# A change to a kernel

A Trainium2 kernel in Tile for eight cores. Each change is traced through the code before it is run; then its result is given, and at the end why.

## The inputs

From the reference program:

~~~python
kernel_name = 'mk_seq_preln_d1_jaxref_r4_cf9b87'
~~~

The reference program's inputs, by name, type and shape, before any split over the cores:

~~~text
L0_attn_input_tensor: bfloat16 [4, 1024, 256]
L0_attn_ln_gamma: bfloat16 [256]
L0_attn_ln_beta: bfloat16 [256]
L0_attn_W_in: bfloat16 [256, 1160]
L0_attn_b_in: bfloat16 [1160]
L0_attn_A_log: bfloat16 [8]
L0_attn_D_skip: bfloat16 [8]
L0_attn_dt_bias: bfloat16 [8]
L0_attn_W_out: bfloat16 [512, 256]
L0_attn_b_out: bfloat16 [256]
L0_ffn_Wr: bfloat16 [8, 256]
L0_ffn_br: bfloat16 [8]
L0_ffn_Wl1: bfloat16 [8, 256, 1024]
L0_ffn_bl1: bfloat16 [8, 1024]
L0_ffn_Wl2: bfloat16 [8, 512, 256]
L0_ffn_bl2: bfloat16 [8, 256]
L0_ffn_biases_N: bfloat16 [8]
~~~

## The kernel

This version passes the check below.

~~~python
import concourse.bass as bass
from concourse import mybir
F32 = mybir.dt.float32
BF = mybir.dt.bfloat16
ACT = mybir.ActivationFunctionType
OP = mybir.AluOpType
EPS = 1e-5
NT = 4
ORDERED = {mybir.EngineType.PE, mybir.EngineType.Activation, mybir.EngineType.DVE, mybir.EngineType.Pool}
def input_shard_spec():
    return {"L0_attn_input_tensor": (("core_a", "core_b"), "hbm", None)}
def kernel(tc, ins, outs):
    nc = tc.nc
    V, S, G, PE = nc.vector, nc.scalar, nc.gpsimd, nc.tensor
    out = outs[0]
    x = ins["L0_attn_input_tensor"]
    W_in, W_out = ins["L0_attn_W_in"], ins["L0_attn_W_out"]
    Wl1, Wl2 = ins["L0_ffn_Wl1"], ins["L0_ffn_Wl2"]
    with (
        tc.sbuf_pool(name="const", bufs=1) as cp,
        tc.sbuf_pool(name="work", bufs=2) as wp,
        tc.psum_pool(name="ps", bufs=1) as pp,
    ):
        pid = nc.vector.partition_id()
        def ps_t():
            return pp.tile([128, 1024], BF, tag="pt", name="pt", bufs=2)
        def ps_m(shape=(128, 512)):
            return pp.tile(list(shape), F32, tag="mm", name="mm", bufs=6)
        x_sb = cp.tile([128, NT, 256], BF, name="x_sb")
        xv = x[:, :, :].rearrange("b (c p) d -> p (b c) d", p=128)
        nc.sync.dma_start(out=x_sb[:, 0:2, :], in_=xv[:, 0:2, :])
        nc.scalar.dma_start(out=x_sb[:, 2:4, :], in_=xv[:, 2:4, :])
        w_in = cp.tile([128, 2, 1160], BF, name="w_in")
        w_inv = W_in[:, :].rearrange("(k p) n -> p k n", p=128)
        nc.scalar.dma_start(out=w_in[:, :, 512:1160], in_=w_inv[:, :, 512:1160])
        vec = cp.tile([4, 128], BF, name="vec")
        nc.sync.dma_start(out=vec[0:2, :], in_=ins["L0_attn_ln_gamma"][:].rearrange("(k p) -> k p", p=128))
        nc.sync.dma_start(out=vec[2:4, :], in_=ins["L0_attn_ln_beta"][:].rearrange("(k p) -> k p", p=128))
        srow = cp.tile([1, 32], BF, name="srow")
        nc.sync.dma_start(out=srow[:, 0:8], in_=ins["L0_attn_A_log"][:].unsqueeze(0))
        nc.sync.dma_start(out=srow[:, 8:16], in_=ins["L0_attn_D_skip"][:].unsqueeze(0))
        ones = cp.tile([128, 512], BF, name="ones")
        V.memset(ones[:], 1.0)
        o128 = ones[:, 0:128]
        mhalf = cp.tile([128, 4], F32, name="mhalf")
        V.memset(mhalf[:], -0.5)
        one1 = cp.tile([128, 1], F32, name="one1")
        V.memset(one1[:], 0.0)
        brow = cp.tile([128, 1160], BF, name="brow")
        V.memset(brow[:], 0.0)
        nc.sync.dma_start(out=brow[0:1, :], in_=ins["L0_attn_b_in"][:].unsqueeze(0))
        nc.sync.dma_start(out=brow[1:2, 1152:1160], in_=ins["L0_attn_dt_bias"][:].unsqueeze(0))
        w_cc = cp.tile([128, 2, 128], BF, name="w_cc")
        b_cc = cp.tile([128, 128], BF, name="b_cc")
        V.memset(b_cc[:], 0.0)
        for g in range(2):
            nc.sync.dma_start(out=w_cc[:, :, g * 64 : (g + 1) * 64], in_=w_inv[:, :, 1088:1152])
            nc.sync.dma_start(out=b_cc[0:1, g * 64 : (g + 1) * 64], in_=ins["L0_attn_b_in"][1088:1152].unsqueeze(0))
        nc.sync.dma_start(out=w_in[:, :, 0:512], in_=w_inv[:, :, 0:512])
        w_out = cp.tile([128, 4, 256], BF, name="w_out")
        nc.sync.dma_start(out=w_out[:], in_=W_out[:, :].rearrange("(k p) n -> p k n", p=128))
        bl2 = cp.tile([128, 8, 256], BF, name="bl2")
        nc.sync.dma_start(out=bl2[:].rearrange("p e d -> p (e d)"),
                          in_=ins["L0_ffn_bl2"][:, :].rearrange("e d -> (e d)").partition_broadcast(128))
        wl1 = cp.tile([128, 8, 2, 1024], BF, name="wl1")
        wl2 = cp.tile([128, 8, 4, 256], BF, name="wl2")
        def load_experts(q):
            nc.sync.dma_start(
                out=wl1[:, 2 * q : 2 * q + 2, :, :],
                in_=Wl1[2 * q : 2 * q + 2, :, :].rearrange("e (k p) n -> p e k n", p=128),
            )
            nc.sync.dma_start(
                out=wl2[:, 2 * q : 2 * q + 2, :, :],
                in_=Wl2[2 * q : 2 * q + 2, :, :].rearrange("e (k p) n -> p e k n", p=128),
            )
        vec2 = cp.tile([64, 128], BF, name="vec2")
        wr = cp.tile([8, 256], BF, name="wr")
        bo = cp.tile([128, 272], BF, name="bo")
        V.memset(bo[:], 0.0)
        nc.sync.dma_start(out=bo[0:1, 0:256], in_=ins["L0_attn_b_out"][:].unsqueeze(0))
        nc.sync.dma_start(out=bo[0:1, 256:264], in_=ins["L0_ffn_br"][:].unsqueeze(0))
        nc.sync.dma_start(out=bo[0:1, 264:272], in_=ins["L0_ffn_br"][:].unsqueeze(0))
        nc.sync.dma_start(out=bo[1:2, 264:272], in_=ins["L0_ffn_biases_N"][:].unsqueeze(0))
        nc.sync.dma_start(out=wr[:], in_=ins["L0_ffn_Wr"][:, :])
        nc.sync.dma_start(out=vec2[:, :], in_=ins["L0_ffn_bl1"][:, :].rearrange("e (m p) -> (e m) p", p=128))
        load_experts(0)
        ident = cp.tile([128, 128], BF, name="ident")
        triU = cp.tile([128, 128], BF, name="triU")
        triS = cp.tile([128, 128], BF, name="triS")
        m1 = cp.tile([128, 128], BF, name="m1")
        triX = cp.tile([128, 128, 8], BF, name="triX")
        iotaX = cp.tile([128, 64, 8], BF, name="iotaX")
        flags = cp.tile([128, 2], F32, name="flags")
        V.memset(flags[:, 0:1], 0.0)
        V.memset(flags[:, 1:2], 1.0)
        st = cp.tile([128, NT, 6], F32, name="st")
        mv = cp.tile([128, NT, 2], F32, name="mv")
        rv = cp.tile([128, NT], F32, name="rv")
        u = cp.tile([128, NT, 256], BF, name="u")
        nT = cp.tile([128, 2, 512], BF, name="nT")
        vcol = cp.tile([128, 4], F32, name="vcol")
        bc = cp.tile([128, 16], F32, name="bc")
        eA = cp.tile([128, 8], F32, name="eA")
        D_bc = cp.tile([128, 8], BF, name="D_bc")
        dmy = cp.tile([128, 1], F32, name="dmy")
        dt = cp.tile([128, NT, 8], F32, name="dt")
        a = cp.tile([128, NT, 8], BF, name="a")
        ecs = cp.tile([128, 152], F32, name="ecs")
        dtw = cp.tile([128, 2, NT, 8], F32, name="dtw")
        xwF = cp.tile([128, NT, 8, 64], BF, name="xwF")
        DI = cp.tile([128, 8, 128], BF, name="DI")
        xs = cp.tile([128, NT, 8, 64], BF, name="xs")
        xw = cp.tile([128, 3, 8, 64], BF, name="xw")
        dtx = cp.tile([128, NT, 8, 64], BF, name="dtx")
        Bt = cp.tile([128, NT, 64], BF, name="Bt")
        BT = cp.tile([64, 512], BF, name="BT")
        CT = cp.tile([128, 512], BF, name="CT")
        dec = cp.tile([128, NT, 4], F32, name="dec")
        pdec = cp.tile([128, NT, 4], F32, name="pdec")
        H = cp.tile([128, 3, 256], F32, name="H")
        hp = cp.tile([128, 256], BF, name="hp")
        hb = cp.tile([128, NT, 256], BF, name="hb")
        Fb = cp.tile([128, 256], BF, name="Fb")
        aU = cp.tile([128, NT, 128, 8], BF, name="aU")
        M = cp.tile([128, NT, 8, 128], BF, name="M")
        sz = cp.tile([128, NT, 512], BF, name="sz")
        r1 = cp.tile([128, NT], F32, name="r1")
        nm1 = cp.tile([128, NT], F32, name="nm1")
        base = cp.tile([128, NT, 256], F32, name="base")
        every = cp.tile([128, 8, 256], BF, name="every")
        vcol2 = cp.tile([128, 64], F32, name="vcol2")
        wrT = cp.tile([128, 2, 16], BF, name="wrT")
        x1 = cp.tile([128, NT, 256], F32, name="x1")
        n2 = cp.tile([128, NT, 256], BF, name="n2")
        x2 = cp.tile([128, NT, 256], BF, name="x2")
        s2 = cp.tile([128, NT, 6], F32, name="s2")
        m2 = cp.tile([128, NT, 2], F32, name="m2")
        def spin(n, w=512):
            pw = ps_m()
            for _ in range(n):
                PE.matmul(pw[:, 0:w], lhsT=o128, rhs=ones[:, 0:w], start=True, stop=True)
        def tok(k, c):
            return nT[:, k, c * 128 : (c + 1) * 128]
        def proj(dst, c, lo, hi):
            PE.matmul(dst, lhsT=tok(0, c), rhs=w_in[:, 0, lo:hi], start=True, stop=False)
            PE.matmul(dst, lhsT=tok(1, c), rhs=w_in[:, 1, lo:hi], start=False, stop=False)
            PE.matmul(dst, lhsT=o128, rhs=brow[:, lo:hi], start=False, stop=True)
        def rows(t):
            return t.rearrange("p h d -> p (h d)")
        with tc.manual_schedule(engines=ORDERED):
            G.iota(iotaX[:], pattern=[[1, 64], [0, 8]], base=-256, channel_multiplier=0,
                   allow_small_or_imprecise_dtypes=True)
            G.affine_select(out=ident[:], in_=o128, compare_op=OP.is_equal, fill=0.0, base=0,
                            pattern=[[-1, 128]], channel_multiplier=1)
            G.affine_select(out=triU[:], in_=o128, compare_op=OP.is_ge, fill=0.0, base=0,
                            pattern=[[1, 128]], channel_multiplier=-1)
            G.affine_select(out=m1[:], in_=o128, compare_op=OP.is_gt, fill=0.0, base=0,
                            pattern=[[-1, 128]], channel_multiplier=1)
            S.activation(out=dmy[:], in_=one1[:], func=ACT.Exp)
            for c in range(NT):
                V.bn_stats(out=st[:, c, :], in_=x_sb[:, c, :])
                if c % 2:
                    V.bn_aggr(out=mv[:, c - 1, :], in_=st[:, c - 1, :])
                    V.bn_aggr(out=mv[:, c, :], in_=st[:, c, :])
                    hs = slice(c - 1, c + 1)
                    V.tensor_scalar(out=rv[:, hs], in0=mv[:, hs, 1], scalar1=1.0 + EPS, scalar2=EPS * EPS,
                                    op0=OP.mult, op1=OP.add)
                    G.tensor_tensor(out=rv[:, hs], in0=rv[:, hs], in1=mhalf[:, 0:2], op=OP.pow)
            spin(6)
            pb = ps_m()
            PE.matmul(pb[:, 0:16], lhsT=ones[0:1, 0:128], rhs=srow[:, 0:16], start=True, stop=True)
            pt = ps_t()
            PE.transpose(pt[:, 0:4], vec[:, :], ident[0:4, 0:4])
            V.tensor_copy(out=vcol[:], in_=pt[:, 0:4])
            V.tensor_copy(out=bc[:], in_=pb[:, 0:16])
            V.tensor_copy(out=D_bc[:], in_=pb[:, 8:16])
            V.tensor_scalar(out=r1[:], in0=mv[:, :, 1], scalar1=EPS, scalar2=None, op0=OP.add)
            S.activation(out=eA[:], in_=bc[:, 0:8], func=ACT.Exp)
            S.activation(out=dmy[:], in_=eA[:, 0:1], func=ACT.Softplus)
            G.tensor_copy(out=triX[:], in_=triU[:].unsqueeze(2).to_broadcast([128, 128, 8]))
            G.tensor_tensor(out=r1[:], in0=r1[:], in1=mhalf[:], op=OP.pow)
            G.tensor_tensor(out=DI[:], in0=ident[:].unsqueeze(1).to_broadcast([128, 8, 128]),
                            in1=D_bc[:].unsqueeze(2).to_broadcast([128, 8, 128]), op=OP.mult)
            G.affine_select(out=triS[:], in_=o128, compare_op=OP.is_gt, fill=0.0, base=0,
                            pattern=[[1, 128]], channel_multiplier=-1)
            for hf in range(2):
                pt = ps_t()
                ptv = pt[:].rearrange("p (k t) -> p k t", k=2)
                for c in (2 * hf, 2 * hf + 1):
                    V.tensor_scalar(out=u[:, c, :], in0=x_sb[:, c, :], scalar1=mv[:, c, 0:1],
                                    scalar2=rv[:, c : c + 1], op0=OP.subtract, op1=OP.mult)
                for c in range(2):
                    for k in range(2):
                        PE.transpose(ptv[:, k, c * 128 : (c + 1) * 128],
                                     u[:, 2 * hf + c, k * 128 : (k + 1) * 128], ident[:])
                V.tensor_scalar(out=nT[:, 0, hf * 256 : (hf + 1) * 256], in0=ptv[:, 0, 0:256],
                                scalar1=vcol[:, 0:1], scalar2=vcol[:, 2:3], op0=OP.mult, op1=OP.add)
                S.activation(out=nT[:, 1, hf * 256 : (hf + 1) * 256], in_=ptv[:, 1, 0:256], func=ACT.Identity,
                             scale=vcol[:, 1:2], bias=vcol[:, 3:4])
                if hf == 0:
                    spin(3)
            px = {}
            def x_proj(c):
                px[c] = ps_m()
                proj(px[c][:], c, 512, 1024)
            pdt = ps_m()
            for c in (0, 1):
                proj(pdt[:, c * 8 : c * 8 + 8], c, 1152, 1160)
            x_proj(0)
            for c in (2, 3):
                proj(pdt[:, c * 8 : c * 8 + 8], c, 1152, 1160)
            S.activation(out=dt[:].rearrange("p c h -> p (c h)"), in_=pdt[:, 0:32], func=ACT.Softplus)
            V.scalar_tensor_tensor(out=a[:], in0=dt[:], scalar=-1.0, in1=eA[:].unsqueeze(1).to_broadcast([128, NT, 8]),
                                   op0=OP.mult, op1=OP.mult)
            x_proj(1)
            pBt = ps_m()
            for c in range(2):
                proj(pBt[:, c * 64 : (c + 1) * 64], c, 1024, 1088)
            pcs = ps_m()
            av = a[:].rearrange("p c h -> p (c h)")
            PE.matmul(pcs[:, 96:128], lhsT=m1[:], rhs=av, start=True, stop=False)
            for d in (1, 2, 3):
                PE.matmul(pcs[:, 96 : 128 - 8 * d], lhsT=o128, rhs=av[:, 8 * d : 32], start=False, stop=(d == 3))
            PE.matmul(pcs[:, 0:32], lhsT=triU[:], rhs=av, start=True, stop=True)
            PE.matmul(pcs[:, 32:64], lhsT=m1[:], rhs=av, start=True, stop=True)
            PE.matmul(pcs[:, 64:96], lhsT=o128, rhs=av, start=True, stop=True)
            for d in (1, 2, 3):
                PE.matmul(pcs[:, 120 + 8 * d : 152], lhsT=o128, rhs=av[:, 0 : 32 - 8 * d], start=(d == 1),
                          stop=(d == 3))
            S.activation(out=ecs[:], in_=pcs[:, 0:152], func=ACT.Exp)
            def ec(b, c):
                return ecs[:, 32 * b + 8 * c : 32 * b + 8 * c + 8]
            def a_tri(q, c):
                q.tensor_tensor(out=aU[:, c], in0=triX[:], in1=a[:, c, :].unsqueeze(1).to_broadcast([128, 128, 8]),
                                op=OP.mult)
            a_tri(V, 0)
            a_tri(G, 3)
            for b, k in ((0, 3), (1, 1)):
                V.tensor_tensor(out=rows(dtw[:, b]), in0=rows(dt[:]), in1=ecs[:, 32 * k : 32 * k + 32], op=OP.mult)
            for c in (2, 3):
                proj(pBt[:, c * 64 : (c + 1) * 64], c, 1024, 1088)
            S.copy(out=rows(Bt[:]), in_=pBt[:, 0:256])
            for c in range(NT):
                if c >= 2:
                    x_proj(c)
                V.tensor_tensor(out=xwF[:, c], in0=px[c][:].rearrange("p (h d) -> p h d", h=8),
                                in1=dtw[:, 0, c, :].unsqueeze(2).to_broadcast([128, 8, 64]), op=OP.mult)
                S.copy(out=rows(xs[:, c]), in_=px[c][:])
                if c < 3:
                    G.tensor_tensor(out=xw[:, c], in0=xs[:, c],
                                    in1=dtw[:, 1, c, :].unsqueeze(2).to_broadcast([128, 8, 64]), op=OP.mult)
            pF = ps_m()
            def final_state(c):
                for g in range(2):
                    PE.matmul(pF[64 * g : 64 * g + 64, 0:256], lhsT=Bt[:, c, :],
                              rhs=rows(xwF[:, c, 4 * g : 4 * g + 4, :]), start=(c == 0), stop=(c == 3))
            final_state(0)
            final_state(1)
            pB = ps_m()
            for k in range(2):
                PE.matmul(pB[0:64, :], lhsT=w_in[:, k, 1024:1088], rhs=nT[:, k, :], start=(k == 0), stop=False)
            PE.matmul(pB[0:64, :], lhsT=brow[:, 1024:1088], rhs=ones[:], start=False, stop=True)
            final_state(2)
            final_state(3)
            S.copy(out=Fb[:], in_=pF[:, 0:256])
            S.copy(out=BT[:], in_=pB[0:64, :])
            V.tensor_copy(out=dec[0:64], in_=ecs[0:64, 64:96].rearrange("p (c h) -> p c h", h=8)[:, :, 0:4])
            V.tensor_copy(out=dec[64:128], in_=ecs[64:128, 64:96].rearrange("p (c h) -> p c h", h=8)[:, :, 4:8])
            a_tri(V, 1)
            for e in (2, 4, 6):
                V.tensor_copy(out=wl1[0:1, e, 0, 0:1], in_=Fb[0:1, 0:1])
                V.tensor_copy(out=wl2[0:1, e, 0, 0:1], in_=Fb[0:1, 0:1])
            for q in (1, 2, 3):
                load_experts(q)
            pC = ps_m()
            for k in range(2):
                PE.matmul(pC[:], lhsT=w_cc[:, k, :], rhs=nT[:, k, :], start=(k == 0), stop=False)
            PE.matmul(pC[:], lhsT=b_cc[:], rhs=ones[:], start=False, stop=True)
            S.copy(out=CT[:], in_=pC[:])
            with tc.collective(replica_groups=[list(range(8))], shared_outs=[every[:]], sems=1) as cc:
                (recv,) = cc.sems
                inc = cc.remote_dma_broadcast_einops(every[:], Fb[:], remote_sem=recv, repeat="R p f -> S p R f")
                for c in range(NT):
                    G.tensor_tensor(out=dtx[:, c], in0=xs[:, c],
                                    in1=dt[:, c, :].unsqueeze(2).to_broadcast([128, 8, 64]), op=OP.mult)
                for c in (1, 2, 3):
                    for g in range(2):
                        ps = slice(64 * g, 64 * g + 64)
                        G.tensor_copy(out=pdec[ps, c], in_=ecs[ps, 120 + 8 * c + 4 * g : 124 + 8 * c + 4 * g])
                cc.wait_inc(recv, inc, acquire=[every[:]])
            def decay(c):
                cs = slice(c * 128, (c + 1) * 128)
                L = wp.tile([128, 8, 128], BF, name="L")
                for g in range(2):
                    pD = ps_m()
                    PE.matmul(pD[:], lhsT=m1[:], rhs=aU[:, c, 64 * g : 64 * g + 64, :].rearrange("p t h -> p (t h)"),
                              start=True, stop=True)
                    S.activation(out=L[:, :, 64 * g : 64 * g + 64], in_=pD[:].rearrange("p (t h) -> p h t", h=8),
                                 func=ACT.Exp)
                pG = ps_m()
                PE.matmul(pG[:, 0:128], lhsT=BT[:, cs], rhs=CT[0:64, cs], start=True, stop=True)
                Gm = wp.tile([128, 128], BF, name="Gm")
                V.tensor_tensor(out=Gm[:], in0=pG[:, 0:128], in1=triU[:], op=OP.mult)
                V.tensor_tensor(out=M[:, c, :, :], in0=L[:], in1=Gm[:].unsqueeze(1).to_broadcast([128, 8, 128]),
                                op=OP.mult)
            def h4(t):
                return t.rearrange("p (h d) -> p h d", h=4)
            def state(c):
                pS = ps_m()
                for g in range(2):
                    PE.matmul(pS[64 * g : 64 * g + 64, 0:256], lhsT=Bt[:, c, :],
                              rhs=rows(xw[:, c, 4 * g : 4 * g + 4, :]), start=True, stop=True)
                if c == 0:
                    V.tensor_copy(out=H[:, 0, :], in_=pS[:, 0:256])
                else:
                    t = wp.tile([128, 4, 64], F32, name="ht", bufs=3)
                    V.tensor_tensor(out=t[:], in0=h4(H[:, c - 1, :]),
                                    in1=dec[:, c, :].unsqueeze(2).to_broadcast([128, 4, 64]), op=OP.mult)
                    V.tensor_tensor(out=H[:, c, :], in0=rows(t[:]), in1=pS[:, 0:256], op=OP.add)
            a_tri(V, 2)
            decay(0)
            state(0)
            decay(1)
            state(1)
            decay(2)
            state(2)
            decay(3)
            pt = ps_t()
            PE.transpose(pt[:, 0:64], vec2[:, :], ident[0:64, 0:64])
            for k in range(2):
                PE.transpose(pt[:, 64 + k * 8 : 72 + k * 8], wr[:, k * 128 : (k + 1) * 128], ident[0:8, 0:8])
            V.tensor_copy(out=vcol2[:], in_=pt[:, 0:64])
            V.tensor_copy(out=wrT[:].rearrange("p k (b e) -> p k b e", b=2),
                          in_=pt[:, 64:80].rearrange("p (k e) -> p k e", k=2).unsqueeze(2).to_broadcast([128, 2, 2, 8]))
            V.scalar_tensor_tensor(out=nm1[:], in0=mv[:, :, 0], scalar=-1.0, in1=r1[:], op0=OP.mult, op1=OP.mult)
            V.tensor_scalar(out=r1[:], in0=r1[:], scalar1=1.0, scalar2=None, op0=OP.add)
            for c in range(NT):
                pz = ps_m()
                proj(pz[:], c, 0, 512)
                S.activation(out=sz[:, c, :], in_=pz[:], func=ACT.Silu)
            half = nc.vector.snap(pid % 2)
            slot = nc.vector.snap(pid // 2)
            V.tensor_scalar(out=hp[:].unsqueeze(1),
                            in0=every[:].rearrange("p (b z) f -> p b z f", z=2)[:, bass.ds(slot, 1), 0, :],
                            scalar1=flags[:, bass.ds(half, 1)], scalar2=None, op0=OP.mult)
            hts = {}
            for c in (1, 2, 3):
                hts[c] = wp.tile([128, 4, 64], F32, name="ht", bufs=3)
                G.tensor_tensor(out=hts[c][:], in0=h4(hp[:]),
                                in1=pdec[:, c, :].unsqueeze(2).to_broadcast([128, 4, 64]), op=OP.mult)
            def make_hb(c):
                V.tensor_tensor(out=hb[:, c, :], in0=rows(hts[c][:]), in1=H[:, c - 1, :], op=OP.add)
            tis, py, ygs, yTs = {}, {}, {}, {}
            def inter(c):
                cs = slice(c * 128, (c + 1) * 128)
                pI = [ps_m(), ps_m()]
                tis[c] = wp.tile([128, 8, 64], BF, name="ti")
                for g in range(2):
                    ps = slice(64 * g, 64 * g + 64)
                    st_in = hb[ps, c, :] if c else hp[ps, :]
                    PE.matmul(pI[g][:, 0:256], lhsT=CT[ps, cs], rhs=st_in, start=True, stop=True)
                for g in range(2):
                    V.tensor_tensor(out=tis[c][:, 4 * g : 4 * g + 4, :], in0=h4(pI[g][:, 0:256]),
                                    in1=ec(0, c)[:, 4 * g : 4 * g + 4].unsqueeze(2).to_broadcast([128, 4, 64]),
                                    op=OP.mult)
            def y_in(c):
                py[c] = ps_m()
                for h in range(8):
                    PE.matmul(py[c][:, h * 64 : (h + 1) * 64], lhsT=DI[:, h, :], rhs=xs[:, c, h, :], start=(h == 0),
                              stop=False)
                for h in range(8):
                    PE.matmul(py[c][:, h * 64 : (h + 1) * 64], lhsT=M[:, c, h, :], rhs=dtx[:, c, h, :], start=False,
                              stop=False)
            def y_out(c):
                PE.matmul(py[c][:], lhsT=ident[:], rhs=rows(tis[c][:]), start=False, stop=True)
                ygs[c] = wp.tile([128, 512], BF, name="yg")
                V.tensor_tensor(out=ygs[c][:], in0=py[c][:], in1=sz[:, c, :], op=OP.mult)
            def t_stage(c):
                pt = ps_t()
                for k in range(4):
                    PE.transpose(pt[:, k * 128 : (k + 1) * 128], ygs[c][:, k * 128 : (k + 1) * 128], ident[:])
                yTs[c] = wp.tile([128, 4, 128], BF, name="yT")
                S.copy(out=yTs[c][:].rearrange("p k t -> p (k t)"), in_=pt[:, 0:512])
            def base_of(c):
                S.activation(out=base[:, c, :], in_=x_sb[:, c, :], func=ACT.Identity, scale=r1[:, c : c + 1],
                             bias=nm1[:, c : c + 1])
            def o_stage(c):
                po = ps_m()
                for k in range(4):
                    PE.matmul(po[:, 0:256], lhsT=yTs[c][:, k, :], rhs=w_out[:, k, :], start=(k == 0), stop=False)
                PE.matmul(po[:, 0:256], lhsT=o128, rhs=bo[:, 0:256], start=False, stop=True)
                V.tensor_tensor(out=x1[:, c, :], in0=po[:, 0:256], in1=base[:, c, :], op=OP.add)
                V.bn_stats(out=s2[:, c, :], in_=x1[:, c, :])
            R = {0: {}, 1: {}}
            def r_stats(hf):
                r = R[hf]
                for c in (2 * hf, 2 * hf + 1):
                    V.bn_aggr(out=m2[:, c, :], in_=s2[:, c, :])
                r["rs"] = wp.tile([128, 2], F32, name="rs")
                V.tensor_scalar(out=r["rs"][:], in0=m2[:, 2 * hf : 2 * hf + 2, 1], scalar1=EPS, scalar2=None, op0=OP.add)
                G.tensor_tensor(out=r["rs"][:], in0=r["rs"][:], in1=mhalf[:, 0:2], op=OP.pow)
            def r_norm(hf):
                r = R[hf]
                n2T = r["n2T"] = wp.tile([128, 2, 256], BF, name="n2T")
                pt = ps_t()
                for i in range(2):
                    c = 2 * hf + i
                    V.tensor_scalar(out=n2[:, c, :], in0=x1[:, c, :], scalar1=m2[:, c, 0:1],
                                    scalar2=r["rs"][:, i : i + 1], op0=OP.subtract, op1=OP.mult)
                    for k in range(2):
                        PE.transpose(pt[:, k * 256 + i * 128 : k * 256 + (i + 1) * 128],
                                     n2[:, c, k * 128 : (k + 1) * 128], ident[:])
                V.tensor_copy(out=n2T[:, 0, :], in_=pt[:, 0:256])
                S.copy(out=n2T[:, 1, :], in_=pt[:, 256:512])
            def r_top(hf):
                r = R[hf]
                pr = r["pr"] = ps_m()
                for i in range(2):
                    o = pr[:, i * 16 : i * 16 + 16]
                    PE.matmul(o, lhsT=o128, rhs=bo[:, 256:272], start=True, stop=False)
                    for k in range(2):
                        PE.matmul(o, lhsT=r["n2T"][:, k, i * 128 : (i + 1) * 128], rhs=wrT[:, k, :], start=False,
                                  stop=(k == 1))
                mx = wp.tile([128, 2, 8], F32, name="mx")
                mk = r["mk"] = wp.tile([128, 2, 8], BF, name="mk")
                for i in range(2):
                    V.max(out=mx[:, i, :], in_=pr[:, i * 16 + 8 : i * 16 + 16])
                V.tensor_tensor(out=mk[:], in0=pr[:, 0:32].rearrange("p (i b e) -> p i b e", i=2, b=2)[:, :, 1, :],
                                in1=mx[:, :, 1:2].to_broadcast([128, 2, 8]), op=OP.is_ge)
            def r_slots(hf):
                r = R[hf]
                pk = ps_m()
                PE.matmul(pk[:, 0:16], lhsT=triS[:], rhs=rows(r["mk"][:]), start=True, stop=True)
                pos = wp.tile([128, 2, 8], BF, name="pos")
                V.scalar_tensor_tensor(out=rows(pos[:]), in0=rows(r["mk"][:]), scalar=-256.0, in1=pk[:, 0:16],
                                       op0=OP.mult, op1=OP.add)
                P = r["P"] = wp.tile([128, 2, 64, 8], BF, name="P")
                for i in range(2):
                    V.tensor_tensor(out=P[:, i], in0=iotaX[:],
                                    in1=pos[:, i, :].unsqueeze(1).to_broadcast([128, 64, 8]), op=OP.is_equal)
            def r_gates(hf):
                r = R[hf]
                ms = wp.tile([128, 2, 8], F32, name="ms")
                sS = wp.tile([128, 2], F32, name="sS")
                th = wp.tile([128, 2, 8], F32, name="th")
                for i in range(2):
                    sc = r["pr"][:, i * 16 : i * 16 + 8]
                    V.scalar_tensor_tensor(out=ms[:, i, :], in0=sc, scalar=-0.5, in1=r["mk"][:, i, :], op0=OP.mult,
                                           op1=OP.mult, accum_out=sS[:, i : i + 1])
                    S.activation(out=th[:, i, :], in_=sc, func=ACT.Tanh, bias=sS[:, i : i + 1])
                r["ew"] = wp.tile([128, 2, 8], BF, name="ew")
                V.tensor_scalar(out=r["ew"][:], in0=th[:], scalar1=0.5, scalar2=0.5, op0=OP.mult, op1=OP.add)
            def r_gather(hf):
                r = R[hf]
                xg = r["xg"] = wp.tile([128, 8, 2, 2, 64], BF, name="xg")
                for i in range(2):
                    c = 2 * hf + i
                    for k in range(2):
                        pg = ps_m()
                        PE.matmul(pg[:], lhsT=n2[:, c, k * 128 : (k + 1) * 128], rhs=rows(r["P"][:, i]), start=True,
                                  stop=True)
                        src = pg[:].rearrange("p (c e) -> p e c", e=8)
                        if k:
                            S.copy(out=xg[:, :, k, i, :], in_=src)
                        else:
                            V.tensor_copy(out=xg[:, :, k, i, :], in_=src)
            def r_scatter(hf):
                r = R[hf]
                Pw = wp.tile([128, 2, 64, 8], BF, name="Pw")
                PT = r["PT"] = wp.tile([128, 8, 128], BF, name="PT")
                pt = ps_t()
                for i in range(2):
                    V.tensor_tensor(out=Pw[:, i], in0=r["P"][:, i],
                                    in1=r["ew"][:, i, :].unsqueeze(1).to_broadcast([128, 64, 8]), op=OP.mult)
                    for e in range(8):
                        PE.transpose(pt[64 * i : 64 * i + 64, e * 128 : (e + 1) * 128], Pw[:, i, :, e], ident[:])
                S.copy(out=PT[:].rearrange("p e t -> p (e t)"), in_=pt[:])
            def experts(hf, hooks):
                xg, PT = R[hf]["xg"], None
                acc = [ps_m(), ps_m()]
                ys = [None] * 8
                def up(e):
                    xe = xg[:, e].rearrange("p k i c -> p k (i c)")
                    pa, pb = ps_m(), ps_m()
                    for m in range(4):
                        for k in range(2):
                            PE.matmul(pa[:, m * 128 : (m + 1) * 128], lhsT=wl1[:, e, k, m * 128 : (m + 1) * 128],
                                      rhs=xe[:, k, :], start=(k == 0), stop=(k == 1))
                    for m in range(4):
                        for k in range(2):
                            PE.matmul(pb[:, m * 128 : (m + 1) * 128],
                                      lhsT=wl1[:, e, k, 512 + m * 128 : 512 + (m + 1) * 128],
                                      rhs=xe[:, k, :], start=(k == 0), stop=(k == 1))
                    hT = wp.tile([128, 4, 128], BF, name="hT")
                    for m in range(4):
                        sa = wp.tile([128, 128], BF, name="sa", bufs=4)
                        j = e * 8 + m
                        S.activation(out=sa[:], in_=pa[:, m * 128 : (m + 1) * 128], func=ACT.Silu,
                                     bias=vcol2[:, j : j + 1])
                        V.scalar_tensor_tensor(out=hT[:, m, :], in0=pb[:, m * 128 : (m + 1) * 128],
                                               scalar=vcol2[:, j + 4 : j + 5], in1=sa[:], op0=OP.add, op1=OP.mult)
                    return hT
                def down(e, hT):
                    p = ps_m()
                    for m in range(4):
                        PE.matmul(p[:, 0:256], lhsT=hT[:, m, :], rhs=wl2[:, e, m, :], start=(m == 0), stop=(m == 3))
                    ys[e] = wp.tile([128, 256], BF, name="ys", bufs=3)
                    V.tensor_tensor(out=ys[e][:], in0=p[:, 0:256], in1=bl2[:, e, :], op=OP.add)
                def scat(e):
                    for i in range(2):
                        ps = slice(64 * i, 64 * i + 64)
                        PE.matmul(acc[i][:, 0:256], lhsT=R[hf]["PT"][ps, e, :], rhs=ys[e][ps, :], start=(e == 0), stop=(e == 7))
                hTs = {}
                for step in range(8 + 2):
                    if step < 8:
                        hTs[step] = up(step)
                    if step in hooks:
                        hooks[step]()
                    if 1 <= step < 9:
                        down(step - 1, hTs.pop(step - 1))
                    if step >= 2:
                        scat(step - 2)
                for i in range(2):
                    c = 2 * hf + i
                    V.tensor_tensor(out=x2[:, c, :], in0=acc[i][:, 0:256], in1=x1[:, c, :], op=OP.add)
            ov = out[:, :, :].rearrange("b s d -> (b s) d").rearrange("(r c p) d -> p r c d", r=8, p=128)
            def send(hf):
                ga = cp.tile([128, 8, 512], BF, name=f"ga{hf}")
                with tc.collective(replica_groups=[list(range(8))], shared_outs=[ga[:]], sems=1) as cc:
                    (recv,) = cc.sems
                    inc = cc.remote_dma_broadcast_einops(
                        ga[:], x2[:, 2 * hf : 2 * hf + 2, :].rearrange("p c d -> p (c d)"), remote_sem=recv,
                        repeat="R p f -> S p R f")
                    cc.wait_inc(recv, inc, acquire=[ga[:]])
                gv = ga[:].rearrange("p r (c d) -> p r c d", c=2)
                for i in range(2):
                    q = nc.sync if i else nc.scalar
                    q.dma_start(out=ov[:, :, 2 * hf + i], in_=gv[:, :, i])
            make_hb(1)
            inter(0)
            y_in(0)
            inter(1)
            y_out(0)
            make_hb(2)
            y_in(1)
            t_stage(0)
            base_of(0)
            y_out(1)
            o_stage(0)
            t_stage(1)
            base_of(1)
            inter(2)
            o_stage(1)
            r_stats(0)
            y_in(2)
            make_hb(3)
            y_out(2)
            r_norm(0)
            t_stage(2)
            base_of(2)
            inter(3)
            y_in(3)
            r_top(0)
            y_out(3)
            r_slots(0)
            o_stage(2)
            r_gather(0)
            t_stage(3)
            base_of(3)
            r_gates(0)
            r_scatter(0)
            o_stage(3)
            r_stats(1)
            hooks = {0: lambda: r_norm(1), 1: lambda: r_top(1), 2: lambda: r_slots(1), 3: lambda: r_gates(1),
                     4: lambda: r_scatter(1), 7: lambda: r_gather(1)}
            experts(0, hooks)
            send(0)
            experts(1, {})
            send(1)
~~~

## The check

Each version is built for the chip and then run in the instruction-level simulator with its race detector on. The run must end, and the outputs must be finite and agree with the reference within bounds. A version can fail by a data race, a semaphore race, a deadlock, NaN or inf, wrong values, a read of memory that it has not written, or a refusal by the build. The simulator fills memory that was never written with NaN and refuses most reads of bytes that still belong to an earlier tile. Tile gives a tile its slot at its first write; tiles of one tag take their slots in the order in which the code first writes them, while other ready work may be reordered; a deadlock over slots is found when the kernel is built.

## Change 1, to the kernel above

~~~diff
--- before.py
+++ after.py
@@ -21,7 +21,6 @@
         tc.sbuf_pool(name="work", bufs=2) as wp,
         tc.psum_pool(name="ps", bufs=1) as pp,
     ):
-        pid = nc.vector.partition_id()
         def ps_t():
             return pp.tile([128, 1024], BF, tag="pt", name="pt", bufs=2)
         def ps_m(shape=(128, 512)):
@@ -148,6 +147,9 @@
         def rows(t):
             return t.rearrange("p h d -> p (h d)")
         with tc.manual_schedule(engines=ORDERED):
+            pid = nc.vector.partition_id()
+            half = nc.vector.snap(pid % 2)
+            slot = nc.vector.snap(pid // 2)
             G.iota(iotaX[:], pattern=[[1, 64], [0, 8]], base=-256, channel_multiplier=0,
                    allow_small_or_imprecise_dtypes=True)
             G.affine_select(out=ident[:], in_=o128, compare_op=OP.is_equal, fill=0.0, base=0,
@@ -313,48 +315,26 @@
                 if c == 0:
                     V.tensor_copy(out=H[:, 0, :], in_=pS[:, 0:256])
                 else:
-                    t = wp.tile([128, 4, 64], F32, name="ht", bufs=3)
+                    t = wp.tile([128, 4, 64], F32, name="ht", bufs=5)
                     V.tensor_tensor(out=t[:], in0=h4(H[:, c - 1, :]),
                                     in1=dec[:, c, :].unsqueeze(2).to_broadcast([128, 4, 64]), op=OP.mult)
                     V.tensor_tensor(out=H[:, c, :], in0=rows(t[:]), in1=pS[:, 0:256], op=OP.add)
-            a_tri(V, 2)
-            decay(0)
-            state(0)
-            decay(1)
-            state(1)
-            decay(2)
-            state(2)
-            decay(3)
-            pt = ps_t()
-            PE.transpose(pt[:, 0:64], vec2[:, :], ident[0:64, 0:64])
-            for k in range(2):
-                PE.transpose(pt[:, 64 + k * 8 : 72 + k * 8], wr[:, k * 128 : (k + 1) * 128], ident[0:8, 0:8])
-            V.tensor_copy(out=vcol2[:], in_=pt[:, 0:64])
-            V.tensor_copy(out=wrT[:].rearrange("p k (b e) -> p k b e", b=2),
-                          in_=pt[:, 64:80].rearrange("p (k e) -> p k e", k=2).unsqueeze(2).to_broadcast([128, 2, 2, 8]))
-            V.scalar_tensor_tensor(out=nm1[:], in0=mv[:, :, 0], scalar=-1.0, in1=r1[:], op0=OP.mult, op1=OP.mult)
-            V.tensor_scalar(out=r1[:], in0=r1[:], scalar1=1.0, scalar2=None, op0=OP.add)
-            for c in range(NT):
-                pz = ps_m()
-                proj(pz[:], c, 0, 512)
-                S.activation(out=sz[:, c, :], in_=pz[:], func=ACT.Silu)
-            half = nc.vector.snap(pid % 2)
-            slot = nc.vector.snap(pid // 2)
-            V.tensor_scalar(out=hp[:].unsqueeze(1),
-                            in0=every[:].rearrange("p (b z) f -> p b z f", z=2)[:, bass.ds(slot, 1), 0, :],
-                            scalar1=flags[:, bass.ds(half, 1)], scalar2=None, op0=OP.mult)
             hts = {}
-            for c in (1, 2, 3):
-                hts[c] = wp.tile([128, 4, 64], F32, name="ht", bufs=3)
-                G.tensor_tensor(out=hts[c][:], in0=h4(hp[:]),
-                                in1=pdec[:, c, :].unsqueeze(2).to_broadcast([128, 4, 64]), op=OP.mult)
+            def receive():
+                V.tensor_scalar(out=hp[:].unsqueeze(1),
+                                in0=every[:].rearrange("p (b z) f -> p b z f", z=2)[:, bass.ds(slot, 1), 0, :],
+                                scalar1=flags[:, bass.ds(half, 1)], scalar2=None, op0=OP.mult)
+                for c in (1, 2, 3):
+                    hts[c] = wp.tile([128, 4, 64], F32, name="ht", bufs=5)
+                    G.tensor_tensor(out=hts[c][:], in0=h4(hp[:]),
+                                    in1=pdec[:, c, :].unsqueeze(2).to_broadcast([128, 4, 64]), op=OP.mult)
             def make_hb(c):
                 V.tensor_tensor(out=hb[:, c, :], in0=rows(hts[c][:]), in1=H[:, c - 1, :], op=OP.add)
             tis, py, ygs, yTs = {}, {}, {}, {}
             def inter(c):
                 cs = slice(c * 128, (c + 1) * 128)
                 pI = [ps_m(), ps_m()]
-                tis[c] = wp.tile([128, 8, 64], BF, name="ti")
+                tis[c] = wp.tile([128, 8, 64], BF, name="ti", bufs=4)
                 for g in range(2):
                     ps = slice(64 * g, 64 * g + 64)
                     st_in = hb[ps, c, :] if c else hp[ps, :]
@@ -382,8 +362,12 @@
                 yTs[c] = wp.tile([128, 4, 128], BF, name="yT")
                 S.copy(out=yTs[c][:].rearrange("p k t -> p (k t)"), in_=pt[:, 0:512])
             def base_of(c):
-                S.activation(out=base[:, c, :], in_=x_sb[:, c, :], func=ACT.Identity, scale=r1[:, c : c + 1],
-                             bias=nm1[:, c : c + 1])
+                G.tensor_scalar(out=base[:, c, :], in0=x_sb[:, c, :], scalar1=r1[:, c : c + 1],
+                                scalar2=nm1[:, c : c + 1], op0=OP.mult, op1=OP.add)
+            def z_gate(c):
+                pz = ps_m()
+                proj(pz[:], c, 0, 512)
+                S.activation(out=sz[:, c, :], in_=pz[:], func=ACT.Silu)
             def o_stage(c):
                 po = ps_m()
                 for k in range(4):
@@ -475,54 +459,45 @@
                     for e in range(8):
                         PE.transpose(pt[64 * i : 64 * i + 64, e * 128 : (e + 1) * 128], Pw[:, i, :, e], ident[:])
                 S.copy(out=PT[:].rearrange("p e t -> p (e t)"), in_=pt[:])
-            def experts(hf, hooks):
-                xg, PT = R[hf]["xg"], None
-                acc = [ps_m(), ps_m()]
-                ys = [None] * 8
-                def up(e):
-                    xe = xg[:, e].rearrange("p k i c -> p k (i c)")
-                    pa, pb = ps_m(), ps_m()
-                    for m in range(4):
-                        for k in range(2):
-                            PE.matmul(pa[:, m * 128 : (m + 1) * 128], lhsT=wl1[:, e, k, m * 128 : (m + 1) * 128],
-                                      rhs=xe[:, k, :], start=(k == 0), stop=(k == 1))
-                    for m in range(4):
-                        for k in range(2):
-                            PE.matmul(pb[:, m * 128 : (m + 1) * 128],
-                                      lhsT=wl1[:, e, k, 512 + m * 128 : 512 + (m + 1) * 128],
-                                      rhs=xe[:, k, :], start=(k == 0), stop=(k == 1))
-                    hT = wp.tile([128, 4, 128], BF, name="hT")
-                    for m in range(4):
-                        sa = wp.tile([128, 128], BF, name="sa", bufs=4)
-                        j = e * 8 + m
-                        S.activation(out=sa[:], in_=pa[:, m * 128 : (m + 1) * 128], func=ACT.Silu,
-                                     bias=vcol2[:, j : j + 1])
-                        V.scalar_tensor_tensor(out=hT[:, m, :], in0=pb[:, m * 128 : (m + 1) * 128],
-                                               scalar=vcol2[:, j + 4 : j + 5], in1=sa[:], op0=OP.add, op1=OP.mult)
-                    return hT
-                def down(e, hT):
-                    p = ps_m()
-                    for m in range(4):
-                        PE.matmul(p[:, 0:256], lhsT=hT[:, m, :], rhs=wl2[:, e, m, :], start=(m == 0), stop=(m == 3))
-                    ys[e] = wp.tile([128, 256], BF, name="ys", bufs=3)
-                    V.tensor_tensor(out=ys[e][:], in0=p[:, 0:256], in1=bl2[:, e, :], op=OP.add)
-                def scat(e):
+            xs_, ys, hTs, acc = {}, {}, {}, {}
+            def up(hf, e):
+                xe = R[hf]["xg"][:, e].rearrange("p k i c -> p k (i c)")
+                pa, pb = ps_m(), ps_m()
+                for m in range(4):
+                    for k in range(2):
+                        PE.matmul(pa[:, m * 128 : (m + 1) * 128], lhsT=wl1[:, e, k, m * 128 : (m + 1) * 128],
+                                  rhs=xe[:, k, :], start=(k == 0), stop=(k == 1))
+                for m in range(4):
+                    for k in range(2):
+                        PE.matmul(pb[:, m * 128 : (m + 1) * 128],
+                                  lhsT=wl1[:, e, k, 512 + m * 128 : 512 + (m + 1) * 128],
+                                  rhs=xe[:, k, :], start=(k == 0), stop=(k == 1))
+                hT = hTs[hf, e] = wp.tile([128, 4, 128], BF, name="hT")
+                for m in range(4):
+                    sa = wp.tile([128, 128], BF, name="sa", bufs=4)
+                    j = e * 8 + m
+                    S.activation(out=sa[:], in_=pa[:, m * 128 : (m + 1) * 128], func=ACT.Silu,
+                                 bias=vcol2[:, j : j + 1])
+                    V.scalar_tensor_tensor(out=hT[:, m, :], in0=pb[:, m * 128 : (m + 1) * 128],
+                                           scalar=vcol2[:, j + 4 : j + 5], in1=sa[:], op0=OP.add, op1=OP.mult)
+            def down(hf, e):
+                p = ps_m()
+                hT = hTs.pop((hf, e))
+                for m in range(4):
+                    PE.matmul(p[:, 0:256], lhsT=hT[:, m, :], rhs=wl2[:, e, m, :], start=(m == 0), stop=(m == 3))
+                ys[hf, e] = wp.tile([128, 256], BF, name="ys", bufs=3)
+                V.tensor_tensor(out=ys[hf, e][:], in0=p[:, 0:256], in1=bl2[:, e, :], op=OP.add)
+            def scat(hf, e):
+                if e == 0:
+                    acc[hf] = [ps_m(), ps_m()]
+                for i in range(2):
+                    ps = slice(64 * i, 64 * i + 64)
+                    PE.matmul(acc[hf][i][:, 0:256], lhsT=R[hf]["PT"][ps, e, :], rhs=ys[hf, e][ps, :], start=(e == 0),
+                              stop=(e == 7))
+                if e == 7:
                     for i in range(2):
-                        ps = slice(64 * i, 64 * i + 64)
-                        PE.matmul(acc[i][:, 0:256], lhsT=R[hf]["PT"][ps, e, :], rhs=ys[e][ps, :], start=(e == 0), stop=(e == 7))
-                hTs = {}
-                for step in range(8 + 2):
-                    if step < 8:
-                        hTs[step] = up(step)
-                    if step in hooks:
-                        hooks[step]()
-                    if 1 <= step < 9:
-                        down(step - 1, hTs.pop(step - 1))
-                    if step >= 2:
-                        scat(step - 2)
-                for i in range(2):
-                    c = 2 * hf + i
-                    V.tensor_tensor(out=x2[:, c, :], in0=acc[i][:, 0:256], in1=x1[:, c, :], op=OP.add)
+                        c = 2 * hf + i
+                        V.tensor_tensor(out=x2[:, c, :], in0=acc[hf][i][:, 0:256], in1=x1[:, c, :], op=OP.add)
             ov = out[:, :, :].rearrange("b s d -> (b s) d").rearrange("(r c p) d -> p r c d", r=8, p=128)
             def send(hf):
                 ga = cp.tile([128, 8, 512], BF, name=f"ga{hf}")
@@ -536,44 +511,72 @@
                 for i in range(2):
                     q = nc.sync if i else nc.scalar
                     q.dma_start(out=ov[:, :, 2 * hf + i], in_=gv[:, :, i])
+            a_tri(V, 2)
+            decay(0)
+            state(0)
+            decay(1)
+            receive()
+            inter(0)
+            state(1)
+            decay(2)
             make_hb(1)
-            inter(0)
+            inter(1)
+            state(2)
+            decay(3)
+            make_hb(2)
+            inter(2)
+            make_hb(3)
+            inter(3)
+            pt = ps_t()
+            PE.transpose(pt[:, 0:64], vec2[:, :], ident[0:64, 0:64])
+            for k in range(2):
+                PE.transpose(pt[:, 64 + k * 8 : 72 + k * 8], wr[:, k * 128 : (k + 1) * 128], ident[0:8, 0:8])
+            V.tensor_copy(out=vcol2[:], in_=pt[:, 0:64])
+            V.tensor_copy(out=wrT[:].rearrange("p k (b e) -> p k b e", b=2),
+                          in_=pt[:, 64:80].rearrange("p (k e) -> p k e", k=2).unsqueeze(2).to_broadcast([128, 2, 2, 8]))
+            V.scalar_tensor_tensor(out=nm1[:], in0=mv[:, :, 0], scalar=-1.0, in1=r1[:], op0=OP.mult, op1=OP.mult)
+            V.tensor_scalar(out=r1[:], in0=r1[:], scalar1=1.0, scalar2=None, op0=OP.add)
+            z_gate(0)
+            z_gate(1)
+            for c in range(NT):
+                base_of(c)
             y_in(0)
-            inter(1)
+            z_gate(2)
+            y_in(1)
+            z_gate(3)
             y_out(0)
-            make_hb(2)
-            y_in(1)
             t_stage(0)
-            base_of(0)
             y_out(1)
             o_stage(0)
+            y_in(2)
             t_stage(1)
-            base_of(1)
-            inter(2)
+            y_out(2)
             o_stage(1)
             r_stats(0)
-            y_in(2)
-            make_hb(3)
-            y_out(2)
+            y_in(3)
+            t_stage(2)
+            y_out(3)
             r_norm(0)
-            t_stage(2)
-            base_of(2)
-            inter(3)
-            y_in(3)
+            o_stage(2)
+            t_stage(3)
             r_top(0)
-            y_out(3)
+            o_stage(3)
             r_slots(0)
-            o_stage(2)
+            r_stats(1)
             r_gather(0)
-            t_stage(3)
-            base_of(3)
             r_gates(0)
-            r_scatter(0)
-            o_stage(3)
-            r_stats(1)
-            hooks = {0: lambda: r_norm(1), 1: lambda: r_top(1), 2: lambda: r_slots(1), 3: lambda: r_gates(1),
-                     4: lambda: r_scatter(1), 7: lambda: r_gather(1)}
-            experts(0, hooks)
-            send(0)
-            experts(1, {})
+            hooks = {0: lambda: r_scatter(0), 2: lambda: r_norm(1), 3: lambda: r_top(1), 4: lambda: r_slots(1),
+                     5: lambda: r_gather(1), 6: lambda: (r_gates(1), r_scatter(1))}
+            steps = [(hf, e) for hf in range(2) for e in range(8)]
+            for n in range(18):
+                if n < 16:
+                    up(*steps[n])
+                if n in hooks:
+                    hooks[n]()
+                if 1 <= n < 17:
+                    down(*steps[n - 1])
+                if n >= 2:
+                    scat(*steps[n - 2])
+                if n == 9:
+                    send(0)
             send(1)
~~~

### Trace

1. The diff, hunk by hunk.
 - `partition_id()` moves inside `tc.manual_schedule`, and `half`/`slot` are snapped at its head.
 - Tag `ht` goes from 3 to 5 slots, in `state` and in the hp-times-pdec tiles.
 - The hp/hts block becomes `receive()`, and the z loop becomes `z_gate(c)`.
 - Tag `ti` goes from 2 to 4 slots.
 - `base_of` moves from ScalarE to GpSimd `tensor_scalar`.
 - `experts` is split into `up/down/scat(hf, e)` with dicts `ys`, `hTs`, `acc`.
 - The final sequence is reordered: all four `inter` calls come early, and the two halves run as one 18-step pipeline with `send(0)` at n == 9.

2. Registers. `half` and `slot` are snapped on the Vector engine before `receive()`, the only user, which reads `bass.ds(slot, 1)` and `bass.ds(half, 1)` in a Vector instruction. The expressions are the same, and snapping fixes the values. The earlier code also called `snap` inside the manual schedule. Whether `partition_id()` itself may stand inside it is not printed; no printed line speaks against it.

3. SBUF space. Growth is two `ht` slots (2 x 1024 B) and two `ti` slots (2 x 1024 B), 4 KiB per partition. Constants: wl1 32768, wl2 16384, the two ga tiles 16384, aU and M 16384, and the rest about 75400, near 157300 B. Work: L 4096, Gm 512, ht 5120, ti 4096, yg/yT/n2T 6144, P 4096, xg 8192, Pw 4096, PT 4096, hT 2048, sa 1024, ys 1536, and small ones, near 45600 B. The sum is about 202900 B against roughly 212992 B usable by the Trainium skill's SBUF page. Some 10 KB remains, so it fits.

4. Tag `ht`. The order of first writes is hts[1], hts[2], hts[3] (in `receive()`), then t of `state(1)`, then t of `state(2)`. That is five tiles on five slots, so none waits. With three slots, `state(1)` would have needed `make_hb(1)`, which comes after it. The change to `bufs=5` in both places closes that.

5. Tag `ti`. All four `inter` calls precede `y_out(0)`, so tis[0..3] are all live at once. There are four slots and four tiles; no wait.

6. Data order in the new head. `receive()` writes `hp` from `every`, acquired by `cc.wait_inc(recv, inc, acquire=[every[:]])` earlier in the code. `inter(0)` reads `hp`. `make_hb(1)` reads H[:,0] from `state(0)`; `make_hb(2)` reads H[:,1] from `state(1)`; `make_hb(3)` reads H[:,2] from `state(2)`. Each `inter(c)` follows `make_hb(c)`. pdec is written inside the collective block. `y_in(0)` reads M[:,0] from `decay(0)`. All are written first.

7. Could the early `receive()` hang the cores? It makes the Vector queue wait for the broadcast, but each core sends `Fb` before that, from instructions that precede `receive()` on every engine. No core needs a later instruction of a peer. This closes.

8. `base_of` on GpSimd: in0 is x_sb (BF16, SBUF), the scalars r1 and nm1 are [128,1] F32 of one dtype, and the output is base F32 in SBUF. No PSUM operand. Is r1 the right value? nm1 is computed as -mean*r, then `V.tensor_scalar(out=r1[:] ... scalar1=1.0` adds one, then the four `base_of` calls run. The result is x*(1+r) - mean*r, equal to the ScalarE form. These dependencies are tracked by tile. `o_stage(c)` reads base later.

9. PSUM tag `mm`, six slots, counting tiles whose last access is still ahead.
 - Through `decay`, `state` and `inter`, each tile is finished within its own function; `inter` holds two.
 - `z_gate(0)` and `z_gate(1)` finish. `y_in(0)` holds py0, `z_gate(2)` takes one and ends, `y_in(1)` makes two held, and `z_gate(3)` makes a third briefly. `y_out(0)` and `y_out(1)` release both py.
 - py2 is held across `t_stage(1)`; py3 across `t_stage(2)`. `r_top(0)` holds pr through o_stage(3), pk and four pg tiles, then `r_gates(0)` ends it.

 The peak so far is three or four, below six.

10. The pipeline. n=0: `up(0,0)` uses pa, pb, both consumed in `up`. n=2: `scat(0,0)` writes acc[0], two held. n=3: `up` makes four, then `r_top(1)` adds pr, leaving three held. n=4: pa and pb give five, then pk and p are transient. n=5: pa, pb, then four pg, each evacuated at once, on top of three held. n=6: `up` has five, then `r_gates(1)` ends pr. n=9: `scat(0,7)` ends acc[0] with the x2 additions. n=10: `scat(1,0)` takes acc[1]. The maximum is five, so no slot cycle forms.

11. Tag `pt`, two slots: every `ps_t()` tile is written and evacuated within its own block, including `r_norm(0)` between `t_stage(2)` and `t_stage(3)`. Closed.

12. Two-slot work tags.
 - yg: ygs[2] at `y_out(2)` follows `t_stage(1)`; ygs[3] follows `t_stage(2)`.
 - yT: yTs[2] follows `o_stage(1)`; yTs[3] at `t_stage(3)` follows `o_stage(2)`.
 - hT: `up(n)` writes the second before `down(n-1)` reads the first, two live.
 - ys: `down` writes one per step, read one step later, three slots.
 - xg, P, PT, mk, rs: one tile per half.

13. Order of half 1: `r_stats(1)` after `o_stage(3)`; `r_norm(1)` at n=2, `r_top` 3, `r_slots` 4, `r_gather` 5, `r_gates` and `r_scatter` 6. `up(1,0)` at n=8 reads xg[1], and `scat(1,0)` at n=10 reads PT[1]. For half 0, `r_scatter(0)` at n=0 precedes `scat(0,0)` at n=2. vcol2 and wrT are written before `r_top(0)` and `up(0,0)`.

14. Are row tiles writing one bank? `scat` uses lhsT partitions 64*i and a separate acc[i] tile per i, so they go to different banks. `inter` likewise has pI[g] per g.

15. `send(0)` at n=9 comes after `scat(0,7)` wrote x2 chunks 0 and 1. Its ga0 is a separate constant tile. Its scalar-queue DMA may stall ScalarE until the peers arrive, yet all cores have the same program, and their sends depend only on earlier work. `send(1)` follows `scat(1,7)` at n=17, whose x2 chunks 2 and 3 do not overlap what the first send reads.

16. Weighing: no certain or possible fault was found. The riskiest new point is the `ht` tag with `receive()` moved ahead of `state(1)`, and `bufs=5` closes it. The leftover doubt is `partition_id()` inside the schedule and the builder's view of the GpSimd `tensor_scalar`. The forecast is that the version passes.

Verdict before the run: it passes the check (chance of passing: 83 in 100).

### Result

The version passed the check.

## Why change 1 passed

A near version deadlocked:

~~~text
concourse.bass_interp.DeadlockException: Deadlock detected!
Tile ht_433 (needed by I-434, InstTensorTensor from kernel.py::319) is waiting for a slot of tag 'ht' (without tag= or offset=, a tile's tag is its name) of pool 'work' (bufs=3); all of that tag's slots are held by ht_417, ht_419, ht_421.
If the tiles on a line above must be live at the same time, raise bufs= for their tag or give some of them another tag.
Core 0, ins I-435, InstTensorTensor from kernel.py::321 deadlocked waiting for instruction I-434, InstTensorTensor from kernel.py::319 to complete in instruction I-435
[cut]
~~~

From that version to this one:

~~~diff
--- before.py
+++ after.py
@@ -316,5 +316,5 @@
                     V.tensor_copy(out=H[:, 0, :], in_=pS[:, 0:256])
                 else:
-                    t = wp.tile([128, 4, 64], F32, name="ht", bufs=3)
+                    t = wp.tile([128, 4, 64], F32, name="ht", bufs=5)
                     V.tensor_tensor(out=t[:], in0=h4(H[:, c - 1, :]),
                                     in1=dec[:, c, :].unsqueeze(2).to_broadcast([128, 4, 64]), op=OP.mult)
@@ -326,5 +326,5 @@
                                 scalar1=flags[:, bass.ds(half, 1)], scalar2=None, op0=OP.mult)
                 for c in (1, 2, 3):
-                    hts[c] = wp.tile([128, 4, 64], F32, name="ht", bufs=3)
+                    hts[c] = wp.tile([128, 4, 64], F32, name="ht", bufs=5)
                     G.tensor_tensor(out=hts[c][:], in0=h4(hp[:]),
                                     in1=pdec[:, c, :].unsqueeze(2).to_broadcast([128, 4, 64]), op=OP.mult)
~~~

The deciding place is tag `ht`, because `receive()` now runs before `state(1)` and `state(2)`. First writes in code order are `hts[1]`, `hts[2]`, `hts[3]`, then `t` of `state(1)`, then `t` of `state(2)`. Each `hts[c]` stays live until `make_hb(c)`, and `make_hb(1)` stands after `state(1)` on the Vector queue, whose order `tc.manual_schedule(engines=ORDERED)` keeps. So four tiles must be live when `state(1)` writes `t`. `bufs=5` covers that with one slot to spare; four slots would also satisfy this order (not run).

The near version differs only in `bufs=3` on these two lines. Its message says `ht_433` waits for a slot of tag `ht` while `ht_417`, `ht_419` and `ht_421` hold all three. Counted from the hunk header above, line 319 is the write of `t` in `state` and line 321 the add into `H[:, c, :]`. By the order of first writes, `ht_433` is then `t` of `state(1)` and the three holders are the `hts` tiles. I-435, the add, waits for I-434. The slots could only be freed by a `make_hb` that Vector reaches later, which is a cycle.

In the original kernel `bufs=3` was safe: both `t` tiles were done before the `hts` tiles were written. The deciding rule, that a tag's tiles share its slots, is in the code and the message. The deadlock gives no program, so nothing reaches a chip.

The trace in hindsight. The forecast was right. 

Step 4 decided it: it lists the five first writes in order and says that with three slots `state(1)` would need `make_hb(1)`, which comes later. The near version's message bears that out. The recounts hold: the space sum comes to about 202900 bytes, and tag `mm` needs at most five tiles at once.

The pass settles two doubts left open, `partition_id()` inside the schedule (step 2, where the deciding lines are not printed) and the GpSimd `tensor_scalar` in `base_of` (step 8), as far as the build and the simulator go.

To carry over. When a block that writes long-lived tiles is moved ahead of code that uses the same pool tag, count the tiles of that tag live at each first write and check that the freeing reader does not come later on the same ordered queue.
